# A change to a kernel

A Trainium2 kernel in raw Bass. Each change is traced through the code before it is run; then its result is given, and at the end why.

## The inputs

The reference program's inputs, by name, type and shape:

~~~text
x: float32 [32, 128, 128]
ctx_2048: float32 [32, 128, 256]
mask_BxS2_fk1: float32 [32, 128]
L0_xattn_W_src: float32 [256, 256]
L0_xattn_b_src: float32 [256]
L0_xattn_W_tgt: float32 [128, 128]
L0_xattn_b_tgt: float32 [128]
L0_xattn_W_out: float32 [128, 256]
L0_xattn_b_out: float32 [128]
L0_ffn_gate_w: float32 [8, 128]
L0_ffn_gate_b: float32 [8]
L0_ffn_w0: float32 [8, 256, 128]
L0_ffn_b0: float32 [8, 256]
L0_ffn_w1: float32 [8, 256, 128]
L0_ffn_b1: float32 [8, 256]
L0_ffn_w2: float32 [8, 128, 256]
L0_ffn_b2: float32 [8, 128]
~~~

## The kernel

This version passes the check below. Parts that the changes do not touch are left out, as marked.

~~~python
from contextlib import ExitStack
import concourse.bass as bass
from concourse import mybir
F32 = mybir.dt.float32
BF16 = mybir.dt.bfloat16
I32 = mybir.dt.int32
ALU = mybir.AluOpType
ACT = mybir.ActivationFunctionType
AX_X = mybir.AxisListType.X
P = 128
B, T, D, DS = 32, 128, 128, 256
HEADS, HD = 8, 16
HALF = HEADS // 2
# ... lines 14 to 37 stand in the diff
        engine.wait_ge(sem, count)
def live(b):
    return not isinstance(b, int) or 0 <= b < B
def stand(engine, waits_over):
# ... lines 42 to 48 stand in the diff
        def sem(name):
            return stack.enter_context(nc.semaphore(name))
        xres = sb("xres", [P, B, D])
        rows = sb("rows", [P, B, TOPK, RC])
        ctx = sb("ctx", [P, 4, 2, T])
        wat = sb("wat", [P, W_COLS])
        w01s = sb("w01s", [P, E * 2 * H])
        w2s = sb("w2s", [P, E * 2 * D])
        bias3 = sb("bias3", [P, BIASES], BF16)
# ... lines 58 to 63 stand in the diff
        keyb = sb("keyb", [P, B])
        gbias = sb("gbias", [P, E])
        con = sb("con", [P, C_COLS])
        idsb = sb("idsb", [P, B * TOPK], I32)
        ident_b = sb("ident_b", [P, P], BF16)
        tri_b = sb("tri_b", [P, P], BF16)
# ... lines 70 to 76 stand in the diff
        mv1 = sb("mv1", [P, 4, 2])
        ve1 = sb("ve1", [P, 4])
        rs1 = sb("rs1", [P, 4])
        st2 = sb("st2", [P, 2, 6])
        mv2 = sb("mv2", [P, 4, 2])
# ... lines 82 to 100 left out
        logits = sb("logits", [P, B, E])
        top = sb("top", [P, 2, GB])
        first = sb("first", [P, 2, GB])
        eqs = sb("eqs", [P, GB, E])
        hot = sb("hot", [P, 2, GB, E])
        lower = sb("lower", [P, GB, E])
# ... lines 107 to 113 stand in the diff
        rowinc = sb("rowinc", [P, E])
        counts = sb("counts", [P, 2 * E])
        place = sb("place", [P, E])
# ... lines 117 to 133 stand in the diff
        sorted_rows = nc.dram_tensor("sorted_rows", (TILES * P, RC), F32, kind="Internal").ap()
        expert_out = nc.dram_tensor("expert_out", (B * T * TOPK, D), F32, kind="Internal").ap()
        bank = [stack.enter_context(nc.psum_tensor(f"bank{i}", [P, 512], F32)) for i in range(8)]
        BK_XT, BK_KQ, BK_MAX, BK_SC, BK_PV, BK_TAIL = 0, 1, 2, 4, 6, 7
        ld_x = [sem(f"ld_x{i}") for i in range(4)]
        ld_w = sem("ld_w")
        ld_con = sem("ld_con")
        ld_small = sem("ld_small")
        ld_bias = sem("ld_bias")
        ld_mask = sem("ld_mask")
        ld_ew = sem("ld_ew")
        ld_ctx = [sem(f"ld_ctx{i}") for i in range(4)]
        blanked = sem("blanked")
        blank_ready = sem("blank_ready")
        bias_rows = sem("bias_rows")
        waits_over = sem("waits_over")
        su = sem("setup_vector")
        sg = sem("setup_gpsimd")
        pe_a, pe_b, pe_c, pe_d0, pe_d1, pe_e = (sem(f"pe_{k}") for k in (
            "xn_transposed", "kq", "v", "max0", "max1", "shift_transposed"))
        pe_f0, pe_f1, pe_g, pe_h, pe_i, pe_j, pe_k = (sem(f"pe_{k}") for k in (
            "scores0", "scores1", "weighted", "upd_transposed", "proj", "x2_transposed", "logits"))
        act_exp0, act_exp1, act_xnT, act_x2T, act_updT, act_v = (sem(f"act_{k}") for k in (
            "exp0", "exp1", "xnT", "x2T", "updT", "v"))
        dve_bn1, dve_agg1, dve_xn, dve_max, dve_mh, dve_mneg, dve_mT = (sem(f"dve_{k}") for k in (
            "bn1", "agg1", "xn", "max", "shift_high", "shift", "mT"))
        dve_k, dve_q, dve_rs, dve_upd, dve_x1, dve_bn2, dve_agg2, dve_x2n, dve_logit = (
            sem(f"dve_{k}") for k in ("k", "q", "rsum", "upd", "x1", "bn2", "agg2", "x2n", "logit"))
        pool_v1, pool_rs1, pool_v2, pool_rs2, pool_hm = (sem(f"pool_{k}") for k in (
            "var1", "rstd1", "var2", "rstd2", "headmask"))
        act_kq, act_rows = sem("act_kq_bf16"), sem("act_rows")
# ... lines 165 to 179 stand in the diff
                for u in range(U):
                    step(base + u, u)
        def run_attention(engine, step, after=None):
            for n in range(-4, U):
                step(n, n % U)
# ... lines 185 to 193 left out
        def _(sp):
            sp.dma_start(xres[:, 0:8, :], x[0:8].rearrange("b t d -> t b d")).then_inc(ld_x[0], 16)
            sp.dma_start(con[:], consts).then_inc(ld_con, 16)
            sp.dma_start(wat[:], w_attn).then_inc(ld_w, 16)
            def step(n, u):
                b = n + 4
                if live(b):
                    need(sp, pe_c, b - 3)
                    sp.dma_start(ctx[:, u], ctxT[bass.ds(b, 1)].rearrange("b p c s -> p (b c) s")).then_inc(
                        ld_ctx[u], 16)
            for n in range(-4, 0):
                step(n, n % U)
            for i in range(1, 4):
                sp.dma_start(xres[:, 8 * i:8 * i + 8, :],
# ... lines 208 to 213 stand in the diff
            def load_tile(i, r, q):
                need(sp, y_sent[r], 16 * q)
                sp.dma_start(xs[:, r, :], sorted_rows[bass.ds(i * P, P), :]).then_inc(ld_xs[r], 16)
            pairs = expert_out.rearrange("(b t k) d -> b t (k d)", b=B, k=TOPK)
            def load_pair(b, r):
# ... lines 219 to 245 stand in the diff
            act.dma_start(colsb[:], cols).then_inc(ld_small, 16)
            act.dma_start(gbias[:], gate_b.partition_broadcast(P)).then_inc(ld_small, 16)
            act.dma_start(idsb[:], ids).then_inc(ld_small, 16)
            act.dma_start(bias_f[:], biases).then_inc(ld_bias, 16)
            act.dma_start(maskr[:], mask_row.partition_broadcast(P)).then_inc(ld_mask, 16)
            act.wait_ge(su, 5)
            act.wait_ge(sg, 5)
            for k in range(3):
                act.dma_start(bias3[k:k + 1, :], bias_p[:, k, :]).then_inc(bias_rows, 16)
            act.wait_ge(blank_ready, 2)
            act.dma_start(sorted_rows.rearrange("(i p) c -> p i c", p=P),
                          blank[:].rearrange("p (i c) -> p i c", i=1).to_broadcast([P, TILES, RC])).then_inc(blanked, 16)
            act.wait_ge(su, 9)
            def step(n, u):
                if live(n):
                    p = u % 2
                    for half, (scored, done) in enumerate(((pe_f0, act_exp0), (pe_f1, act_exp1))):
                        need(act, scored, n + 1)
                        need(act, pe_g, n - 1)
                        stand(act, waits_over)
                        nc.scalar.activation(
                            attn[:, p, HALF * half:HALF * half + HALF, :],
                            bank[BK_SC + half][:].rearrange("p (h t) -> p h t", h=HALF), ACT.Exp,
                            bias=keyb[:, bass.ds(n, 1)], scale=HD ** -0.5).then_inc(done, 1)
# ... lines 270 to 273 left out
                if live(n - 2):
                    p = u % 2
                    need(act, dve_x2n, n - 1)
                    src = x2n[:, p, :].rearrange("p (o d) -> p o d", o=1).to_broadcast([P, TOPK, D])
                    nc.scalar.copy(rows[:, bass.ds(n - 2, 1), :, 0:D].rearrange("p b k d -> p (b k) d"),
                                   src).then_inc(act_rows, 1)
                if live(n - 1):
# ... lines 281 to 283 left out
                    nc.scalar.copy(updT[:, p, :], bank[BK_TAIL][:, 0:T]).then_inc(act_updT, 1)
                if live(n + 1):
# ... lines 286 to 288 left out
                    stand(act, waits_over)
                    nc.scalar.activation(vaug[:, p, :, 0:HD],
                                         bank[BK_PV][:, 0:D].rearrange("p (h d) -> p h d", h=HEADS),
                                         ACT.Identity, scale=colsb[:, bass.ds(n + 3, 1)]).then_inc(act_v, 1)
                if live(n + 2):
# ... lines 294 to 298 left out
                    nc.scalar.copy(q4b[:, p], q4[:, p]).then_inc(act_kq, 1)
            def transposed(n, u):
                if live(n + 2):
# ... lines 302 to 304 left out
                    nc.scalar.copy(xnT[:, r, :], bank[BK_XT][:, 0:T]).then_inc(act_xnT, 1)
                if live(n - 2):
                    p = u % 2
                    need(act, pe_j, n - 1)
                    need(act, pe_k, n - 3)
# ... lines 310 to 350 stand in the diff
        def _(pool):
            nc.gpsimd.memset(blank[:], 0.0).then_inc(blank_ready, 1)
            pool.wait_ge(blank_ready, 1)
            nc.gpsimd.memset(blank[:, D:D + 1].bitcast(I32), NOWHERE).then_inc(blank_ready, 1)
            nc.gpsimd.memset(bias3[:], 0.0).then_inc(sg, 1)
            nc.gpsimd.memset(mhalf[:], -0.5).then_inc(sg, 1)
            nc.gpsimd.memset(ones_b[:], 1.0).then_inc(sg, 1)
            nc.gpsimd.memset(mneg[:], 0.0).then_inc(sg, 1)
            nc.gpsimd.memset(vaug[:], 1.0).then_inc(sg, 1)
            nc.gpsimd.memset(onesf[:], 1.0).then_inc(sg, 1)
# ... lines 361 to 364 left out
            def rstd(done, v, agg, mv, ve, rs, c, r):
                need(pool, agg, c)
                stand(pool, waits_over)
                nc.gpsimd.tensor_scalar(ve[:, r:r + 1], mv[:, r, 1:2], EPS, None, ALU.add).then_inc(v, 1)
# ... lines 369 to 371 left out
            def step(n, u):
# ... lines 373 to 375 left out
                if live(n + 3):
                    need(pool, dve_q, n + 2)
                    stand(pool, waits_over)
                    mrow = maskr[:, bass.ds((n + 3) * T, T)].rearrange("p (o t) -> p o t", o=1)
                    nc.gpsimd.tensor_tensor(headmask[:, (u + 1) % 2], mrow.to_broadcast([P, HALF, T]), patt,
                                            ALU.mult).then_inc(pool_hm, 1)
# ... lines 382 to 411 stand in the diff
                nc.gpsimd.indirect_dma_start(
                    out=expert_out,
# ... lines 414 to 420 stand in the diff
            for i in range(TILES // R * R, TILES):
                send_y(i, i % R)
        @block.vector
        def _(dve):
            dve.wait_ge(ld_bias, 16)
            nc.vector.tensor_copy(bias_p[:, 0, :], bias_f[:]).then_inc(su, 1)
            dve.wait_ge(su, 1)
            nc.vector.tensor_tensor(bias_r[:, 0, :], bias_f[:], bias_p[:, 0, :], ALU.subtract).then_inc(su, 1)
# ... lines 429 to 431 left out
            nc.vector.tensor_tensor(bias_r[:, 1, :], bias_r[:, 0, :], bias_p[:, 1, :], ALU.subtract).then_inc(su, 1)
# ... lines 433 to 437 left out
            nc.vector.tensor_copy(row0_b[:], con[:, C_ROW0:C_ROW0 + 1].to_broadcast([P, P])).then_inc(su, 1)
# ... lines 439 to 441 left out
            nc.vector.tensor_scalar(maskb[:], maskr[:], 0.0, FAR, ALU.is_equal, ALU.mult).then_inc(su, 1)
            dve.wait_ge(ld_small, 48)
            nc.vector.tensor_scalar(keyb[:], colsb[:, 2:2 + B], 0.0, FAR, ALU.is_equal, ALU.mult).then_inc(su, 1)
# ... lines 445 to 448 left out
            def stats(b, v, bn, st):
                stand(dve, waits_over)
# ... lines 451 to 456 left out
            def step(n, u):
# ... lines 458 to 472 left out
                if live(n + 1):
                    for half, scored in enumerate((pe_d0, pe_d1)):
                        need(dve, scored, n + 2)
                        last = nc.vector.tensor_reduce(nmax[:, p1, HALF * half:HALF * half + HALF],
# ... lines 477 to 501 left out
                if live(n + 2):
# ... lines 503 to 505 left out
                    for half in range(2):
                        s = slice(64 * half, 64 * half + 64)
                        last = nc.vector.scalar_tensor_tensor(
                            kz[s, p2, half, :], bank[BK_KQ][s, 0:T], colsb[s, 0:1],
                            maskr[s, bass.ds((n + 2) * T, T)], ALU.add, ALU.mult)
                    last.then_inc(dve_k, 1)
                    need(dve, pool_hm, n + 3)
                    q = bank[BK_KQ][:, T:2 * T].rearrange("p (o t) -> p o t", o=1).to_broadcast([P, HALF, T])
                    nc.vector.scalar_tensor_tensor(q4[:, p2], q, colsb[:, 1:2], headmask[:, p2], ALU.add,
                                                   ALU.mult).then_inc(dve_q, 1)
                if live(n - 1):
# ... lines 517 to 519 left out
                    nc.vector.tensor_scalar(x2n[:, p1, :], batch(n - 1), mv2[:, s_1, 0:1], rs2[:, s_1:s_1 + 1],
                                            ALU.subtract, ALU.mult).then_inc(dve_x2n, 1)
                pv = bank[BK_PV][:, 0:HEADS * (HD + 1)].rearrange("p (h d) -> p h d", h=HEADS)
                if live(n):
                    need(dve, pe_g, n + 1)
                    nc.vector.reciprocal(rsum[:, p, :], pv[:, :, HD]).then_inc(dve_rs, 1)
                    need(dve, dve_rs, n + 1)
                    need(dve, pe_h, n - 1)
                    nc.vector.tensor_tensor(upd[:, p, :].rearrange("p (h d) -> p h d", h=HEADS), pv[:, :, 0:HD],
                                            rsum[:, p, :].rearrange("p (h o) -> p h o", o=1).to_broadcast(
                                                [P, HEADS, HD]), ALU.mult).then_inc(dve_upd, 1)
            steps = [0]
            def link(instruction):
                steps[0] += 1
                instruction.then_inc(route, 1)
# ... lines 535 to 561 stand in the diff
                nc.vector.tensor_copy(counts[:], src[:, 0:2 * E]).then_inc(counts_read, 1)
                dve.wait_ge(counts_read, g + 1)
                link(nc.vector.tensor_scalar(tiles_f[:], counts[:, E:2 * E], float(P - 1), None, ALU.add))
                link(nc.vector.tensor_copy(cnt_i[:], tiles_f[:]))
                link(nc.vector.tensor_scalar(cnt_i[:], cnt_i[:], P.bit_length() - 1, None, ALU.logical_shift_right))
                link(nc.vector.tensor_copy(tiles_f[:], cnt_i[:]))
                link(nc.vector.tensor_tensor_scan(tiles_inc[:], onesf[:, 0:E], tiles_f[:], 0.0, ALU.mult, ALU.add))
                link(nc.vector.tensor_tensor(place[:], tiles_inc[:], tiles_f[:], ALU.subtract))
                link(nc.vector.scalar_tensor_tensor(place[:], place[:], float(P), counts[:, 0:E], ALU.mult, ALU.add))
# ... lines 571 to 592 stand in the diff
                if n == ROUTE + 1:
                    choose(0, 1)
                    count(0)
                if n == ROUTE + 2:
# ... lines 597 to 606 left out
            loop_steps(dve, step, U, ROUTE)
            for n in range(ROUTE, ROUTE + U):
                step(n, n % U)
                after(n)
# ... lines 611 to 660 stand in the diff
            ident = con[:, C_IDENT:C_IDENT + P]
            pe.wait_ge(ld_con, 16)
            pe.wait_ge(ld_w, 16)
            pe.wait_ge(bias_rows, 48)
            pe.wait_ge(sg, 7)
            pe.wait_ge(su, 7)
            def mm(o, lhsT, rhs, start=True, stop=True):
                return nc.tensor.matmul(o, lhsT, rhs, start=start, stop=stop)
            def step(n, u):
# ... lines 670 to 673 left out
                if live(n + 2):
                    need(pe, dve_xn, n + 3)
                    need(pe, act_xnT, n + 2)
                    if isinstance(n, int) and n == ROUTE + 3:
                        pe.wait_ge(counts_read, 1)
                    nc.tensor.transpose(bank[BK_XT][:, 0:T], xn[:, u % 2, :], ident).then_inc(pe_a, 1)
                if live(n - 2):
                    need(pe, dve_x2n, n - 1)
                    need(pe, dve_mT, upto(n + 1))
                    nc.tensor.transpose(bank[BK_TAIL][:, 0:T], x2n[:, u % 2, :], ident).then_inc(pe_j, 1)
                if live(n):
                    scores(n, u, 1)
                if live(n - 2):
                    need(pe, act_x2T, n - 1)
                    mm(bank[BK_TAIL][:, 0:E], x2T[:, u % 2, :], wat[:, WG:WG + E]).then_inc(pe_k, 1)
                if live(n + 1):
# ... lines 690 to 692 left out
                    for half, done in enumerate((pe_d0, pe_d1)):
                        dst = bank[BK_MAX + half]
# ... lines 695 to 697 left out
                        for j in range(HALF):
                            last = mm(dst[:, j * T:j * T + T], q4b[:, p, j, :], kb[:, p, half, :], start=False,
# ... lines 700 to 705 left out
                if live(n + 1):
# ... lines 707 to 711 left out
                    dst = bank[BK_PV][:, 0:D]
# ... lines 713 to 715 left out
                if live(n - 1):
                    dst = bank[BK_TAIL][:, 0:D]
# ... lines 718 to 742 left out
            def weighted(n, p, half):
                need(pe, (act_exp0, act_exp1)[half], n + 1)
                for h in range(HALF * half, HALF * half + HALF):
                    last = mm(bank[BK_PV][:, h * (HD + 1):(h + 1) * (HD + 1)], attn[:, p, h, :], vaug[:, p, h, :])
                if half == 1:
                    last.then_inc(pe_g, 1)
            def scores(n, u, half):
                p = u % 2
                dst = bank[BK_SC + half]
# ... lines 752 to 755 left out
                for j in range(HALF):
                    last = mm(dst[:, j * T:j * T + T], sel_b[:, HALF * half + j, :], mT[:, p, :], start=False, stop=j == HALF - 1)
                last.then_inc((pe_f0, pe_f1)[half], 1)
            def count(g, dst):
                pe.wait_ge(counts_in, g + 1)
                mm(dst[:, 0:E], tri_b[:], rowsum_b[:])
                mm(dst[:, E:2 * E], ones_b[:], rowsum_b[:]).then_inc(counted, 1)
            def after(n):
                if n == ROUTE + 2:
# ... lines 765 to 817 stand in the diff
    import concourse.bacc as bacc
    from concourse.bass_utils import run_bass_kernel_spmd
    def get(name):
        return np.asarray(inputs[name])
    def c(a):
        return np.ascontiguousarray(a)
    x, context, mask = get("x"), get("ctx_2048"), get("mask_BxS2_fk1")
    w_src, w_tgt, w_out = get("L0_xattn_W_src"), get("L0_xattn_W_tgt"), get("L0_xattn_W_out")
    b_src = get("L0_xattn_b_src")
    ctxT = c(context.transpose(0, 2, 1).reshape(B, 2, P, T).transpose(0, 2, 1, 3))
    wkT, wvT = w_src[:D].T.reshape(2, P, D), w_src[D:].T.reshape(2, P, D)
    woT = w_out.T.reshape(2, P, D)
# ... lines 830 to 837 stand in the diff
    consts = np.zeros((P, C_COLS), np.float32)
    consts[:, C_IDENT:C_IDENT + P] = np.eye(P)
    consts[:, C_TRI:C_TRI + P] = p[:, None] < p[None, :]
    consts[:, C_PATT:C_PATT + HALF] = (p % 64 // HD)[:, None] == np.arange(HALF)[None, :]
    consts[:, C_SEL:C_SEL + HEADS] = (p // 64 * HALF + p % HALF)[:, None] == np.arange(HEADS)[None, :]
    consts[:, C_ROW0] = p == 0
    consts[:, C_REV:C_REV + E] = E - np.arange(E)[None, :]
    consts[:, C_TILE:C_TILE + GT] = np.arange(GT)[None, :]
# ... lines 846 to 852 stand in the diff
    handles = {k: nc.dram_tensor(k, v.shape, mybir.dt.from_np(v.dtype), kind="ExternalInput").ap()
               for k, v in arrays.items()}
    out = nc.dram_tensor("out", (B, T, D), F32, kind="ExternalOutput").ap()
    build(nc, *handles.values(), out)
    r = run_bass_kernel_spmd(nc, [arrays], core_ids=[0])
    return r.results[0]["out"]
~~~

## The check

Each version is built for the chip and then run in the instruction-level simulator with its race detector on. The run must end, and the outputs must be finite and agree with the reference within bounds. A version can fail by a data race, a semaphore race, a deadlock, NaN or inf, wrong values, a read of memory that it has not written, or a refusal by the build. The simulator fills memory that was never written with NaN and refuses most reads of bytes that still belong to an earlier tile. The race detector takes semaphore waits and drains, with what follows from them, as order. Queue order serves between TensorE's matmuls and transposes, except in the row-tile case below; on another engine it does not order a compute instruction's write after an earlier compute instruction's read, whatever the distance. It also counts as data races, when nothing orders them, two engines on one PSUM bank and 32-partition quadrant, reads included; two matmuls from different row tiles of one tiling mode into one bank and quadrant; and two Pool instructions in which different Q7 cores both read or both write the same 16 partitions, the cores being counted from each operand's start partition. A wait on an engine's compute instruction covers its earlier compute instructions. Most reads of SBUF or PSUM bytes last written under another tensor's name are refused, padding included.

## Change 1, to the kernel above

~~~diff
--- before.py
+++ after.py
@@ -14,24 +14,27 @@
 E, H, TOPK = 8, 256, 2
 EPS = 1e-5
 FAR = -1.0e30
-GROUPS = 2
-GB = B // GROUPS
-GT = GB * T * TOPK // P + E - 1
-TILES = GROUPS * GT
+GROUPS = ((0, 19), (19, 13))
+GB = max(size for _, size in GROUPS)
+GTILES = [size * T * TOPK // P + E - 1 for _, size in GROUPS]
+GT = max(GTILES)
+TILES = sum(GTILES)
 RC = D + 2
 NOWHERE = 1 << 20
 U = 4
 R = 8
-ROUTE = GB + U
+ROUTE = 20
 COMBINE = 7
-assert GB == 2 * R and GT < (COMBINE - 1) * R and COMBINE * R + GB < TILES
-assert ROUTE % U == 0 and B % U == 0
+TURNS_SENT = -(-(TOPK * GROUPS[1][1] + 5) // R)
+PREP = 4
+assert GTILES[0] < (COMBINE - 1) * R and COMBINE * R + 2 + GROUPS[0][1] <= TILES and PREP < R
+assert ROUTE % U == 0 and B % U == 0 and ROUTE - 2 >= GROUPS[0][1] - 1
 WK, WV, WQ, WO, WG = 0, 2 * D, 4 * D, 5 * D, 7 * D
 W_COLS = 7 * D + E
 C_IDENT, C_TRI, C_PATT, C_SEL = 0, P, 2 * P, 2 * P + HALF
 C_ROW0, C_REV, C_TILE = C_SEL + HEADS, C_SEL + HEADS + 1, C_SEL + HEADS + 1 + E
 C_COLS = C_TILE + GT
-BV, BO, B01, B2 = 0, D, 2 * D, 2 * D + E * 2 * H
+BV, BO, B2 = 0, D, 2 * D
 BIASES = B2 + E * D
 def need(engine, sem, count):
     if not isinstance(count, int) or count > 0:
@@ -42,7 +45,7 @@
     engine.sem_inc(waits_over, 1)
 def upto(count):
     return min(count, B) if isinstance(count, int) else count
-def build(nc, x, ctxT, w_attn, cols, mask_row, gate_b, biases, w01, w2, consts, ids, out):
+def build(nc, x, ctxT, w_attn, cols, mask_row, gate_b, biases, b01, w01, w2, consts, ids, out):
     with ExitStack() as stack:
         def sb(name, shape, dt=F32):
             return stack.enter_context(nc.sbuf_tensor(name, shape, dt))
@@ -58,6 +61,7 @@
         bias_f = sb("bias_f", [P, BIASES // P])
         bias_r = sb("bias_r", [P, 2, BIASES // P])
         bias_p = sb("bias_p", [P, 3, BIASES // P], BF16)
+        b01s = sb("b01s", [P, E * 4])
         colsb = sb("colsb", [P, 2 + B])
         maskr = sb("maskr", [P, B * T])
         maskb = sb("maskb", [P, B * T], BF16)
@@ -70,7 +74,7 @@
         ones_b = sb("ones_b", [P, P], BF16)
         row0_b = sb("row0_b", [P, P], BF16)
         sel_b = sb("sel_b", [P, HEADS, P], BF16)
-        onesf = sb("onesf", [P, P])
+        onesf = sb("onesf", [P, E * GB])
         mhalf = sb("mhalf", [P, 1])
         blank = sb("blank", [P, RC])
         st1 = sb("st1", [P, 2, 6])
@@ -107,7 +111,7 @@
         gap = sb("gap", [P, GB])
         gexp = sb("gexp", [P, GB])
         gden = sb("gden", [P, GB])
-        picked = sb("picked", [P, E, GB])
+        picked = sb("picked", [P, E * GB])
         running = sb("running", [P, E * GB])
         rowsum = sb("rowsum", [P, E])
         rowsum_b = sb("rowsum_b", [P, E], BF16)
@@ -117,17 +121,17 @@
         cnt_i = sb("cnt_i", [P, E], I32)
         tiles_f = sb("tiles_f", [P, E])
         tiles_inc = sb("tiles_inc", [P, E])
-        posn = sb("posn", [P, E, GB])
+        posn = sb("posn", [P, E * GB])
         prod = sb("prod", [P, GB, E])
         dest_f = sb("dest_f", [P, 2, GB])
-        dest_i = sb("dest_i", [P, GROUPS, 2, GB], I32)
+        dest_i = sb("dest_i", [P, 2, B], I32)
         tcmp = sb("tcmp", [P, GT, E])
         texp = sb("texp", [P, GT])
         tile_expert = sb("tile_expert", [P, TILES], I32)
         xs = sb("xs", [P, R, RC])
         exT = sb("exT", [P, 2, P])
-        silu = sb("silu", [P, 2, H])
-        hid = sb("hid", [P, 2, H])
+        wbuf = sb("wbuf", [P, 2, 4, P])
+        silu = sb("silu", [P, 2, 2, P])
         hidT = sb("hidT", [P, 2, 2, P])
         ys = sb("ys", [P, R, D])
         yb = sb("yb", [P, R, TOPK, D])
@@ -165,15 +169,17 @@
         route = sem("route_step")
         gap_ready, gexp_ready = sem("gap_ready"), sem("gexp_ready")
         counts_in, counted, counts_read, routed = (sem(k) for k in ("counts_in", "counted", "counts_read", "routed"))
-        sent = [sem(f"rows_sent{g}") for g in range(GROUPS)]
+        sent = [sem(f"rows_sent{g}") for g in range(len(GROUPS))]
         ld_xs = [sem(f"ld_tile{i}") for i in range(R)]
         y_sent = [sem(f"y_sent{i}") for i in range(R)]
-        pe_T, pe_H, pe_A, pe_Y = (sem(f"pe_{k}") for k in ("tile_transposed", "hidden", "hid_transposed", "y"))
-        act_exT, act_silu = sem("act_exT"), sem("act_silu")
-        dve_hid, dve_hidT, dve_y = sem("dve_hid"), sem("dve_hidT"), sem("dve_y")
+        pe_T, pe_H1, pe_H0, pe_Y = (sem(f"pe_{k}") for k in ("tile_transposed", "hidden1", "hidden0", "y"))
+        act_exT, act_silu, act_w = sem("act_exT"), sem("act_silu"), sem("act_w")
+        dve_hid, dve_w, dve_y = sem("dve_hid"), sem("dve_w"), sem("dve_y")
         ld_yb = [sem(f"ld_yb{i}") for i in range(R)]
         dve_y0, dve_out, st_out = sem("dve_y0"), sem("dve_out"), sem("st_out")
         block = stack.enter_context(nc.Block())
+        def expert(engine, i):
+            return engine.value_load(tile_expert[0:1, bass.ds(i, 1)], min_val=0, max_val=E - 1)
         def loop_steps(engine, step, lo, hi):
             with engine.Fori(lo // U, hi // U) as q:
                 base = engine.snap(q * U)
@@ -208,6 +214,7 @@
                              x[8 * i:8 * i + 8].rearrange("b t d -> t b d")).then_inc(ld_x[i], 16)
             for n in range(0, 4):
                 step(n, n % U)
+            sp.dma_start(b01s[:], b01).then_inc(ld_ew, 16)
             sp.dma_start(w01s[:], w01).then_inc(ld_ew, 16)
             sp.dma_start(w2s[:], w2).then_inc(ld_ew, 16)
             loop_steps(sp, step, 4, B - 4)
@@ -219,27 +226,33 @@
                 need(sp, dve_out, b - (R - 1))
                 sp.dma_start(yb[:, r].rearrange("p k d -> p (k d)"),
                              pairs[bass.ds(b, 1)].rearrange("b t c -> (b t) c")).then_inc(ld_yb[r], 16)
-            sp.wait_ge(sent[0], 16 * TOPK * GB)
+            def load_tiles(lo, hi, combining=False):
+                i = lo
+                while i < hi:
+                    if i % R or i + R > hi or combining:
+                        load_tile(i, i % R, i // R)
+                        b = i - COMBINE * R
+                        if combining and b < GROUPS[0][1]:
+                            load_pair(b, b % R)
+                        i += 1
+                    else:
+                        with sp.Fori(i // R, hi // R) as q:
+                            for r in range(R):
+                                load_tile(q * R + r, r, q)
+                        i = hi // R * R
+            sp.wait_ge(sent[0], 16 * TOPK * GROUPS[0][1])
             sp.wait_ge(blanked, 16)
             for i in range(R):
                 load_tile(i, i, 0)
-            with sp.Fori(1, GT // R) as q:
-                for r in range(R):
-                    load_tile(q * R + r, r, q)
-            sp.wait_ge(sent[1], 16 * TOPK * GB)
-            with sp.Fori(GT // R, COMBINE) as q:
-                for r in range(R):
-                    load_tile(q * R + r, r, q)
+            load_tiles(R, GTILES[0])
+            sp.wait_ge(sent[1], 16 * TOPK * GROUPS[1][1])
+            load_tiles(GTILES[0], COMBINE * R)
             for r in range(R):
-                sp.wait_ge(y_sent[r], 16 * len(range(r, GT, R)))
-            for i in range(COMBINE * R, COMBINE * R + GB):
-                load_tile(i, i % R, i // R)
-                load_pair(i - COMBINE * R, i % R)
-            for i in range(COMBINE * R + GB, TILES):
-                load_tile(i, i % R, i // R)
+                sp.wait_ge(y_sent[r], 16 * len(range(r, GTILES[0], R)))
+            load_tiles(COMBINE * R, TILES, combining=True)
             for r in range(R):
                 sp.wait_ge(y_sent[r], 16 * len(range(r, TILES, R)))
-            for b in range(GB, B):
+            for b in range(GROUPS[1][0], B):
                 load_pair(b, b % R)
         @block.scalar
         def _(act):
@@ -310,41 +323,62 @@
                     nc.scalar.copy(x2T[:, p, :], bank[BK_TAIL][:, 0:T]).then_inc(act_x2T, 1)
             def weigh(g):
                 act.wait_ge(gap_ready, g + 1)
-                nc.scalar.activation(gexp[:], gap[:], ACT.Exp).then_inc(gexp_ready, 1)
+                size = GROUPS[g][1]
+                nc.scalar.activation(gexp[:, 0:size], gap[:, 0:size], ACT.Exp).then_inc(gexp_ready, 1)
             def after(n):
                 if n == ROUTE + 2:
                     weigh(0)
             run_attention(act, step, after)
             def tile_T(i, p):
                 need(act, pe_T, i + 1)
-                need(act, pe_H, i - 1)
-                nc.scalar.copy(exT[:, p, :], bank[BK_XT][:, 0:P]).then_inc(act_exT, 1)
+                need(act, pe_H0, i - 1)
+                nc.scalar.copy(exT[:, p, :], bank[(BK_XT, BK_TAIL)[p]][:, 0:P]).then_inc(act_exT, 1)
+            def tile_w(i, p):
+                need(act, pe_H0, i - 1)
+                stand(act, waits_over)
+                e = expert(act, i)
+                nc.scalar.copy(wbuf[:, p, 2:4, :].rearrange("p c h -> p (c h)"),
+                               w01s[:, bass.ds(e * (2 * H) + H, H)]).then_inc(act_w, 1)
             def tile_silu(i, p):
-                need(act, pe_H, i + 1)
+                need(act, pe_H1, i + 1)
                 need(act, dve_hid, i - 1)
-                nc.scalar.activation(silu[:, p, :], bank[BK_MAX + p][:, H:2 * H], ACT.Silu).then_inc(act_silu, 1)
+                stand(act, waits_over)
+                e = expert(act, i)
+                for c in range(2):
+                    last = nc.scalar.activation(silu[:, p, c, :], bank[BK_MAX + p][:, c * P:c * P + P], ACT.Silu,
+                                                bias=b01s[:, bass.ds(e * 4 + (2 + c), 1)])
+                last.then_inc(act_silu, 1)
+            def tile_step(i, p):
+                tile_silu(i, p)
+                if not isinstance(i, int) or i + 2 < TILES:
+                    tile_T(i + 2, p)
+                    tile_w(i + 2, p)
             def store(b):
                 act.wait_ge(dve_out, b + 1)
                 act.dma_start(out[b], xres[:, b, :]).then_inc(st_out, 16)
-            tile_T(0, 0)
-            tile_T(1, 1)
-            weigh(1)
+            act.wait_ge(routed, 1)
+            act.wait_ge(ld_ew, 48)
             for i in range(2):
-                tile_silu(i, i)
-                tile_T(i + 2, i)
-            with act.Fori(1, COMBINE * R // 2) as q:
-                base = act.snap(q * 2)
-                for p in range(2):
-                    tile_silu(base + p, p)
-                    tile_T(base + (p + 2), p)
+                tile_T(i, i)
+                tile_w(i, i)
+            for i in range(R):
+                tile_step(i, i % 2)
+                if i == PREP - 1:
+                    weigh(1)
+            def tile_turns(lo, hi):
+                with act.Fori(lo * R // 2, hi * R // 2) as q:
+                    base = act.snap(q * 2)
+                    for p in range(2):
+                        tile_step(base + p, p)
+            tile_turns(1, GTILES[0] // R - 1)
+            act.wait_ge(routed, 2)
+            tile_turns(GTILES[0] // R - 1, COMBINE)
             for i in range(COMBINE * R, TILES):
-                tile_silu(i, i % 2)
-                if i + 2 < TILES:
-                    tile_T(i + 2, i % 2)
+                tile_step(i, i % 2)
                 b = i - COMBINE * R - 2
-                if 0 <= b < GB:
+                if 0 <= b < GROUPS[0][1]:
                     store(b)
-            for b in range(GB, B):
+            for b in range(GROUPS[0][1], B):
                 store(b)
             act.wait_ge(st_out, 16 * B)
         @block.gpsimd
@@ -382,30 +416,26 @@
                 if live(n - 1):
                     need(pool, dve_x2n, n - 4)
                     rstd(pool_rs2, pool_v2, dve_agg2, mv2, ve2, rs2, n, (u - 1) % 4)
-            def send(g, b):
-                for k in range(TOPK):
-                    nc.gpsimd.indirect_dma_start(
-                        out=sorted_rows,
-                        out_offset=bass.IndirectOffsetOnAxis(ap=dest_i[:, g, k, b - g * GB:b - g * GB + 1], axis=0),
-                        in_=rows[:, b, k, :], in_offset=None,
-                        bounds_check=TILES * P - 1, oob_is_err=False).then_inc(sent[g], 16)
+            def send(g, b, k):
+                nc.gpsimd.indirect_dma_start(
+                    out=sorted_rows,
+                    out_offset=bass.IndirectOffsetOnAxis(ap=dest_i[:, k, b:b + 1], axis=0),
+                    in_=rows[:, b, k, :], in_offset=None,
+                    bounds_check=TILES * P - 1, oob_is_err=False).then_inc(sent[g], 16)
             for n in range(-4, U):
                 step(n, n % U)
             loop_steps(pool, step, U, ROUTE + U)
-            waiting = list(range(GB))
+            waiting = [(b, k) for b in range(GROUPS[0][1]) for k in range(TOPK)]
+            per_step = -(-len(waiting) // (B + 3 - ROUTE - U))
             for n in range(ROUTE + U, B + 3):
                 step(n, n % U)
                 if n == ROUTE + U:
                     pool.wait_ge(blanked, 16)
                     pool.wait_ge(routed, 1)
-                    pool.wait_ge(act_rows, GB)
-                for b in waiting[:2]:
-                    send(0, b)
-                waiting = waiting[2:]
-            pool.wait_ge(routed, 2)
-            pool.wait_ge(act_rows, B)
-            for b in range(GB, B):
-                send(1, b)
+                    pool.wait_ge(act_rows, GROUPS[0][1])
+                for b, k in waiting[:per_step]:
+                    send(0, b, k)
+                waiting = waiting[per_step:]
             def send_y(i, r):
                 need(pool, dve_y, i + 1)
                 stand(pool, waits_over)
@@ -414,7 +444,21 @@
                     out_offset=bass.IndirectOffsetOnAxis(ap=xs[:, r, D:D + 1].bitcast(I32), axis=0),
                     in_=ys[:, r, :], in_offset=None,
                     bounds_check=B * T * TOPK - 1, oob_is_err=False).then_inc(y_sent[r], 16)
-            with pool.Fori(0, TILES // R) as q:
+            def send_some(i):
+                pair = i - PREP - 1
+                if pair < TOPK * GROUPS[1][1]:
+                    send(1, GROUPS[1][0] + pair // TOPK, pair % TOPK)
+            for i in range(R):
+                if i == PREP + 1:
+                    pool.wait_ge(act_rows, B)
+                    pool.wait_ge(routed, 2)
+                send_y(i, i)
+                if i > PREP:
+                    send_some(i)
+            for i in range(R, TURNS_SENT * R):
+                send_y(i, i % R)
+                send_some(i)
+            with pool.Fori(TURNS_SENT, TILES // R) as q:
                 base = pool.snap(q * R)
                 for r in range(R):
                     send_y(base + r, r)
@@ -535,27 +579,38 @@
                 dve.wait_ge(route, steps[0])
             def wide(ap, shape, where):
                 return ap.rearrange(where, o=1).to_broadcast(shape)
-            rev = con[:, C_REV:C_REV + E].rearrange("p (o e) -> p o e", o=1).to_broadcast([P, GB, E])
-            pk = picked[:].rearrange("p e b -> p (e b)")
+            def of_group(g):
+                lo, size = GROUPS[g]
+                return slice(lo, lo + size), size
             def choose(g, k):
-                src = lower[:] if k else logits[:, GB * g:GB * g + GB, :]
+                members, size = of_group(g)
+                shape = [P, size, E]
+                rev = con[:, C_REV:C_REV + E].rearrange("p (o e) -> p o e", o=1).to_broadcast(shape)
+                src = lower[:, 0:size] if k else logits[:, members, :]
                 if k == 0:
-                    dve.wait_ge(dve_logit, GB * (g + 1))
-                link(nc.vector.tensor_reduce(top[:, k, :], src, AX_X, ALU.max))
-                link(nc.vector.tensor_tensor(eqs[:], src, wide(top[:, k, :], [P, GB, E], "p (b o) -> p b o"),
+                    dve.wait_ge(dve_logit, members.stop)
+                eq, best, which = eqs[:, 0:size], top[:, k, 0:size], first[:, k, 0:size]
+                link(nc.vector.tensor_reduce(best, src, AX_X, ALU.max))
+                link(nc.vector.tensor_tensor(eq, src, wide(best, shape, "p (b o) -> p b o"), ALU.is_equal))
+                link(nc.vector.tensor_tensor(eq, eq, rev, ALU.mult))
+                link(nc.vector.tensor_reduce(which, eq, AX_X, ALU.max))
+                link(nc.vector.tensor_tensor(hot[:, k, 0:size], wide(which, shape, "p (b o) -> p b o"), rev,
                                              ALU.is_equal))
-                link(nc.vector.tensor_tensor(eqs[:], eqs[:], rev, ALU.mult))
-                link(nc.vector.tensor_reduce(first[:, k, :], eqs[:], AX_X, ALU.max))
-                link(nc.vector.tensor_tensor(hot[:, k], wide(first[:, k, :], [P, GB, E], "p (b o) -> p b o"),
-                                             rev, ALU.is_equal))
                 if k == 0:
-                    link(nc.vector.scalar_tensor_tensor(lower[:], hot[:, 0], -3.0e38, src, ALU.mult, ALU.add))
+                    link(nc.vector.scalar_tensor_tensor(lower[:, 0:size], hot[:, 0, 0:size], -3.0e38, src, ALU.mult,
+                                                        ALU.add))
             def count(g):
-                nc.vector.tensor_tensor(gap[:], top[:, 1, :], top[:, 0, :], ALU.subtract).then_inc(gap_ready, 1)
-                link(nc.vector.tensor_tensor(picked[:].rearrange("p e b -> p b e"), hot[:, 0], hot[:, 1], ALU.add))
-                link(nc.vector.tensor_reduce(rowsum[:], picked[:], AX_X, ALU.add))
+                size = of_group(g)[1]
+                nc.vector.tensor_tensor(gap[:, 0:size], top[:, 1, 0:size], top[:, 0, 0:size], ALU.subtract).then_inc(
+                    gap_ready, 1)
+                pk = picked[:, 0:E * size]
+                by_expert = pk.rearrange("p (e b) -> p e b", e=E)
+                link(nc.vector.tensor_tensor(pk.rearrange("p (e b) -> p b e", e=E), hot[:, 0, 0:size],
+                                             hot[:, 1, 0:size], ALU.add))
+                link(nc.vector.tensor_reduce(rowsum[:], by_expert, AX_X, ALU.add))
                 nc.vector.tensor_copy(rowsum_b[:], rowsum[:]).then_inc(counts_in, 1)
-                link(nc.vector.tensor_tensor_scan(running[:], onesf[:, 0:E * GB], pk, 0.0, ALU.mult, ALU.add))
+                link(nc.vector.tensor_tensor_scan(running[:, 0:E * size], onesf[:, 0:E * size], pk, 0.0, ALU.mult,
+                                                  ALU.add))
                 link(nc.vector.tensor_tensor_scan(rowinc[:], onesf[:, 0:E], rowsum[:], 0.0, ALU.mult, ALU.add))
             def read_counts(g, src):
                 dve.wait_ge(counted, g + 1)
@@ -571,22 +626,33 @@
                 link(nc.vector.tensor_tensor(place[:], place[:], rowinc[:], ALU.subtract))
                 link(nc.vector.tensor_tensor(place[:], place[:], rowsum[:], ALU.add))
             def route_rows(g):
-                link(nc.vector.tensor_tensor(posn[:].rearrange("p e b -> p (e b)"), running[:], pk, ALU.subtract))
-                link(nc.vector.tensor_tensor(posn[:], posn[:], wide(place[:], [P, E, GB], "p (e o) -> p e o"), ALU.add))
+                members, size = of_group(g)
+                first_tile = sum(GTILES[:g])
+                pos = posn[:, 0:E * size]
+                by_expert = pos.rearrange("p (e b) -> p e b", e=E)
+                link(nc.vector.tensor_tensor(pos, running[:, 0:E * size], picked[:, 0:E * size], ALU.subtract))
+                link(nc.vector.tensor_tensor(by_expert, by_expert, wide(place[:], [P, E, size], "p (e o) -> p e o"),
+                                             ALU.add))
                 for k in range(TOPK):
-                    link(nc.vector.tensor_tensor(prod[:], hot[:, k], posn[:].rearrange("p e b -> p b e"), ALU.mult))
-                    link(nc.vector.tensor_reduce(dest_f[:, k, :], prod[:], AX_X, ALU.add))
-                link(nc.vector.tensor_scalar(dest_i[:, g], dest_f[:], float(g * GT * P), None, ALU.add))
+                    link(nc.vector.tensor_tensor(prod[:, 0:size], hot[:, k, 0:size],
+                                                 pos.rearrange("p (e b) -> p b e", e=E), ALU.mult))
+                    link(nc.vector.tensor_reduce(dest_f[:, k, 0:size], prod[:, 0:size], AX_X, ALU.add))
+                link(nc.vector.tensor_scalar(dest_i[:, :, members], dest_f[:, :, 0:size], float(first_tile * P), None,
+                                             ALU.add))
+                tiles = GTILES[g]
+                shape = [P, tiles, E]
                 link(nc.vector.tensor_tensor(
-                    tcmp[:], tiles_inc[:].rearrange("p (o e) -> p o e", o=1).to_broadcast([P, GT, E]),
-                    wide(con[:, C_TILE:C_TILE + GT], [P, GT, E], "p (i o) -> p i o"), ALU.is_le))
-                link(nc.vector.tensor_reduce(texp[:], tcmp[:], AX_X, ALU.add))
-                link(nc.vector.tensor_scalar(tile_expert[:, GT * g:GT * g + GT], texp[:], float(E - 1), None, ALU.min))
+                    tcmp[:, 0:tiles], tiles_inc[:].rearrange("p (o e) -> p o e", o=1).to_broadcast(shape),
+                    wide(con[:, C_TILE:C_TILE + tiles], shape, "p (i o) -> p i o"), ALU.is_le))
+                link(nc.vector.tensor_reduce(texp[:, 0:tiles], tcmp[:, 0:tiles], AX_X, ALU.add))
+                link(nc.vector.tensor_scalar(tile_expert[:, first_tile:first_tile + tiles], texp[:, 0:tiles],
+                                             float(E - 1), None, ALU.min))
                 dve.wait_ge(gexp_ready, g + 1)
-                link(nc.vector.tensor_scalar(gden[:], gexp[:], 1.0, None, ALU.add))
-                weight = rows[:, GB * g:GB * g + GB, :, D + 1]
-                link(nc.vector.reciprocal(weight[:, :, 0], gden[:]))
-                nc.vector.tensor_tensor(weight[:, :, 1], gexp[:], weight[:, :, 0], ALU.mult).then_inc(routed, 1)
+                link(nc.vector.tensor_scalar(gden[:, 0:size], gexp[:, 0:size], 1.0, None, ALU.add))
+                weight = rows[:, members, :, D + 1]
+                link(nc.vector.reciprocal(weight[:, :, 0], gden[:, 0:size]))
+                nc.vector.tensor_tensor(weight[:, :, 1], gexp[:, 0:size], weight[:, :, 0], ALU.mult).then_inc(
+                    routed, 1)
             def after(n):
                 if n == ROUTE:
                     choose(0, 0)
@@ -611,50 +677,62 @@
             loop_steps(dve, step, ROUTE + U, B - U)
             for n in range(B - U, B + 3):
                 step(n, n % U)
-            for k in range(TOPK):
-                choose(1, k)
-            count(1)
-            def tile_hidT(i, p):
-                need(dve, pe_A, i + 1)
+            def tile_w(i, p):
+                need(dve, pe_H0, i - 1)
+                e = expert(dve, i)
+                nc.vector.tensor_copy(wbuf[:, p, 0:2, :].rearrange("p c h -> p (c h)"),
+                                      w01s[:, bass.ds(e * (2 * H), H)]).then_inc(dve_w, 1)
+            def tile_hid(i, p):
+                need(dve, act_silu, i + 1)
+                need(dve, pe_H0, i + 1)
                 need(dve, pe_Y, i - 1)
-                nc.vector.tensor_copy(hidT[:, p], bank[BK_KQ][:, 0:2 * P].rearrange("p (c t) -> p c t", c=2)).then_inc(
-                    dve_hidT, 1)
+                stand(dve, waits_over)
+                e = expert(dve, i)
+                for c in range(2):
+                    last = nc.vector.scalar_tensor_tensor(
+                        hidT[:, p, c, :], bank[BK_SC + p][:, c * P:c * P + P], b01s[:, bass.ds(e * 4 + c, 1)],
+                        silu[:, p, c, :], ALU.add, ALU.mult)
+                last.then_inc(dve_hid, 1)
             def tile_y(i, r, q):
                 need(dve, pe_Y, i + 1)
                 need(dve, y_sent[r], 16 * q)
-                nc.vector.tensor_scalar(ys[:, r, :], bank[BK_PV][:, 0:D], xs[:, r, D + 1:D + 2], None,
+                nc.vector.tensor_scalar(ys[:, r, :], bank[(BK_KQ, BK_PV)[r % 2]][:, 0:D], xs[:, r, D + 1:D + 2], None,
                                         ALU.mult).then_inc(dve_y, 1)
-            def tile_hid(i, p):
-                need(dve, act_silu, i + 1)
-                need(dve, pe_A, i - 1)
-                nc.vector.tensor_tensor(hid[:, p, :], bank[BK_MAX + p][:, 0:H], silu[:, p, :], ALU.mult).then_inc(
-                    dve_hid, 1)
             def tile_step(i, r, q, qy):
-                if not isinstance(i, int) or i >= 2:
-                    tile_hidT(i - 2, r % 2)
-                    tile_y(i - 2, (r - 2) % R, qy)
-                if not isinstance(i, int) or i < TILES:
+                static = isinstance(i, int)
+                if not static or i < TILES:
                     tile_hid(i, r % 2)
+                if not static or i >= 1:
+                    tile_y(i - 1, (r - 1) % R, qy)
+                if not static or i + 2 < TILES:
+                    tile_w(i + 2, r % 2)
             def combine(b, r, q):
                 dve.wait_ge(ld_yb[r], 16 * (q + 1))
                 nc.vector.tensor_tensor(batch(b), batch(b), yb[:, r, 0, :], ALU.add).then_inc(dve_y0, 1)
                 dve.wait_ge(dve_y0, b + 1)
                 nc.vector.tensor_tensor(batch(b), batch(b), yb[:, r, 1, :], ALU.add).then_inc(dve_out, 1)
+            dve.wait_ge(ld_ew, 48)
+            for i in range(2):
+                tile_w(i, i)
             for i in range(R):
                 tile_step(i, i, 0, 0)
-                if i == 1:
+                if i < TOPK:
+                    choose(1, i)
+                if i == PREP - 2:
+                    count(1)
+                if i == PREP - 1:
                     read_counts(1, bank[BK_TAIL])
-                if i == 2:
+                if i == PREP:
                     route_rows(1)
             with dve.Fori(1, COMBINE) as q:
                 for r in range(R):
-                    tile_step(q * R + r, r, q, q - 1 if r < 2 else q)
-            for i in range(COMBINE * R, TILES + 2):
-                tile_step(i, i % R, i // R, (i - 2) // R)
+                    tile_step(q * R + r, r, q, q - 1 if r < 1 else q)
+            for i in range(COMBINE * R, TILES + 1):
+                tile_step(i, i % R, i // R, (i - 1) // R)
                 b = i - COMBINE * R - 2
-                if 0 <= b < GB:
+                if 0 <= b < GROUPS[0][1]:
                     combine(b, b % R, b // R)
-            for b in range(GB, B):
+            for b in range(GROUPS[0][1], B):
                 combine(b, b % R, b // R)
         @block.tensor
         def _(pe):
@@ -765,53 +843,59 @@
                     pe.wait_ge(act_xnT, n + 3)
                     count(0, bank[BK_XT])
             run_attention(pe, step, after)
-            def expert(i):
-                return pe.value_load(tile_expert[0:1, bass.ds(i, 1)], min_val=0, max_val=E - 1)
             def tile_T(i, r, q):
                 need(pe, ld_xs[r], (q + 1) * 16)
-                need(pe, act_exT, i)
-                nc.tensor.transpose(bank[BK_XT][:, 0:P], xs[:, r, 0:D], ident).then_inc(pe_T, 1)
-            def tile_H(i, p, e):
+                need(pe, act_exT, i - 1)
+                nc.tensor.transpose(bank[(BK_XT, BK_TAIL)[r % 2]][:, 0:P], xs[:, r, 0:D], ident).then_inc(pe_T, 1)
+            def tile_H(i, p):
                 need(pe, act_exT, i + 1)
+                need(pe, act_w, i + 1)
+                need(pe, act_silu, i - 1)
+                for c in range(2):
+                    last = mm(bank[BK_MAX + p][:, c * P:c * P + P], wbuf[:, p, 2 + c, :], exT[:, p, :])
+                last.then_inc(pe_H1, 1)
+                need(pe, dve_w, i + 1)
                 need(pe, dve_hid, i - 1)
-                dst = bank[BK_MAX + p][:]
-                mm(dst, exT[:, p, :], w01s[:, bass.ds(e * (2 * H), 2 * H)], stop=False)
-                mm(dst, ones_b[:], bias3[:, bass.ds(e * (2 * H) + B01, 2 * H)], start=False).then_inc(pe_H, 1)
-            def tile_A(i, p):
+                for c in range(2):
+                    last = mm(bank[BK_SC + p][:, c * P:c * P + P], wbuf[:, p, c, :], exT[:, p, :])
+                last.then_inc(pe_H0, 1)
+            def tile_Y(i, p):
                 need(pe, dve_hid, i + 1)
-                need(pe, dve_hidT, i)
-                for c in range(2):
-                    last = nc.tensor.transpose(bank[BK_KQ][:, c * P:c * P + P], hid[:, p, c * P:c * P + P], ident)
-                last.then_inc(pe_A, 1)
-            def tile_Y(i, p, e):
-                need(pe, dve_hidT, i + 1)
-                need(pe, dve_y, i)
-                dst = bank[BK_PV][:, 0:D]
+                need(pe, dve_y, i - 1)
+                e = expert(pe, i)
+                dst = bank[(BK_KQ, BK_PV)[p]][:, 0:D]
                 for c in range(2):
                     mm(dst, hidT[:, p, c, :], w2s[:, bass.ds(e * (2 * D) + c * D, D)], start=c == 0, stop=False)
                 mm(dst, ones_b[:], bias3[:, bass.ds(e * D + B2, D)], start=False).then_inc(pe_Y, 1)
-            def tile_step(i, r, q, ahead=True):
+            def tile_step(i, r, q):
                 static = isinstance(i, int)
-                if not static or i >= 2:
-                    tile_A(i - 2, r % 2)
                 if not static or i < TILES:
-                    tile_H(i, r % 2, expert(i))
-                if not static or i >= 2:
-                    tile_Y(i - 2, r % 2, expert(i - 2))
+                    tile_H(i, r % 2)
+                if not static or i >= 1:
+                    tile_Y(i - 1, (r - 1) % 2)
                 if not static or i + 2 < TILES:
+                    if static and i == PREP - 1:
+                        pe.wait_ge(counts_read, 2)
                     tile_T(i + 2, (r + 2) % R, q if r < R - 2 else q + 1)
-            pe.wait_ge(ld_ew, 32)
+            pe.wait_ge(ld_ew, 48)
+            pe.wait_ge(routed, 1)
+            pe.wait_ge(dve_logit, B)
+            pe.wait_ge(dve_upd, B)
             tile_T(0, 0, 0)
             tile_T(1, 1, 0)
             for i in range(R):
                 tile_step(i, i, 0)
-                if i == 0:
+                if i == PREP - 2:
+                    pe.wait_ge(act_exT, i + 2)
                     count(1, bank[BK_TAIL])
+            def tile_turns(lo, hi):
+                with pe.Fori(lo, hi) as q:
+                    for r in range(R):
+                        tile_step(q * R + r, r, q)
+            tile_turns(1, GTILES[0] // R)
             pe.wait_ge(routed, 2)
-            with pe.Fori(1, TILES // R) as q:
-                for r in range(R):
-                    tile_step(q * R + r, r, q)
-            for i in range(TILES // R * R, TILES + 2):
+            tile_turns(GTILES[0] // R, TILES // R)
+            for i in range(TILES // R * R, TILES + 1):
                 tile_step(i, i % R, i // R)
 def kernel(**inputs):
     import numpy as np
@@ -830,8 +914,8 @@
     w_attn = c(np.concatenate([wkT[0], wkT[1], wvT[0], wvT[1], w_tgt.T, woT[0], woT[1], get("L0_ffn_gate_w").T], 1))
     cols = c(np.concatenate([b_src[:D, None], get("L0_xattn_b_tgt")[:, None], mask.T], 1))
     biases = c(np.concatenate([b_src[D:], get("L0_xattn_b_out"),
-                               np.concatenate([get("L0_ffn_b0"), get("L0_ffn_b1")], 1).reshape(-1),
                                get("L0_ffn_b2").reshape(-1)]).reshape(P, BIASES // P))
+    b01 = c(np.stack([get("L0_ffn_b0"), get("L0_ffn_b1")], 1).reshape(E, 2, 2, P).transpose(3, 0, 1, 2).reshape(P, E * 4))
     w01 = c(np.concatenate([get("L0_ffn_w0"), get("L0_ffn_w1")], 1).transpose(2, 0, 1).reshape(P, E * 2 * H))
     w2 = c(get("L0_ffn_w2").reshape(E, D, 2, P).transpose(3, 0, 2, 1).reshape(P, E * 2 * D))
     p = np.arange(P)
@@ -846,7 +930,7 @@
     token = (np.arange(B)[None, :, None] * T + p[:, None, None]) * TOPK + np.arange(TOPK)[None, None, :]
     arrays = {
         "x": c(x), "ctxT": ctxT, "w_attn": w_attn, "cols": cols, "mask_row": c(mask.reshape(1, -1)[0]),
-        "gate_b": c(get("L0_ffn_gate_b")), "biases": biases, "w01": w01, "w2": w2, "consts": consts,
+        "gate_b": c(get("L0_ffn_gate_b")), "biases": biases, "b01": b01, "w01": w01, "w2": w2, "consts": consts,
         "ids": c(token.reshape(P, B * TOPK).astype(np.int32)),
     }
     nc = bacc.Bacc("TRN2", target_bir_lowering=False, num_devices=1)
~~~

### Trace

1. The hunks in order.
 - Constants: `GROUPS = ((0, 19), (19, 13))`, so `GB` = 19, `GTILES` = [45, 33], `GT` = 45, `TILES` = 78 (before: 2 x 39 = 78). `ROUTE` stays 20, `PREP` = 4, `TURNS_SENT` = ceil(31/8) = 4. `BIASES` falls from 5376 to 1280.
 - Buffers: `b01s`, `wbuf` are new, `hid` goes; `onesf`, `picked`, `posn`, `dest_i`, `silu` change shape.
 - Semaphores: `pe_H1`, `pe_H0`, `act_w`, `dve_w` replace `pe_H`, `pe_A`, `dve_hidT`.
 - SP: `b01s` load, `load_tiles`, new bounds.
 - ACT: `tile_w`, biased `tile_silu`, `weigh(1)` after tile 3, stores.
 - Pool: `send(g, b, k)`, group 1 sends mixed into `send_y`.
 - DVE: routing sized by group, group 1 routing inside the first tiles, `tile_w`, fused `tile_hid`.
 - PE: hidden computed transposed; banks 0/7, 2/3, 4/5, 1/6 alternate; `count(1)` after tile 2.
 - Host: `b01` array, shorter `biases`.

2. Asserts: 45 < 48; 56+2+19 = 77 <= 78; 4 < 8; 18 >= 18. All hold. Space: `bias3` loses 8192 bytes per partition and `hid` 2048; `wbuf` adds 4096, the rest well under 2 KiB. The total shrinks.

3. Does `choose(0, 0)` after step 20 hang on `dve.wait_ge(dve_logit, 19)`, a wait on DVE's own work? The logit read is in left-out lines, but the printed ones place it. PE step n writes logits of batch n-2 to `BK_TAIL`, then `dst = bank[BK_TAIL][:, 0:D]` of batch n-1 over the same columns. DVE step n writes x2n of n-1, which needs that projection, so the logit of n-2 must be read by then. Step 20 thus covers batch 18, count 19. No hang.

4. Group 0 sends: 38 pairs, `per_step` = ceil(38/11) = 4 over n = 24..34, 44 slots. `act_rows` >= 19 is reached at ACT step 20 (batch n-2). `sent[0]` totals 16*38, which is SP's wait. Closed.

5. Group 1 routing against the tile pipeline, as a possible deadlock. DVE finishes `tile_step(2)` from PE's H(2), Y(1) and ACT's silu(2), then `count(1)` raises `counts_in` to 2. PE, after its own `tile_step(2)`, waits `act_exT` >= 4 (ACT copies tile 3 in step 1), then `counts_in` >= 2. PE step 3 does H(3), Y(2), then waits `counts_read` >= 2. DVE step 3 needs only H(3), Y(2), silu(3), all earlier than that wait, and then `read_counts(1, ...)`. PE goes on with T(5). ACT, held in T(5), then runs `weigh(1)`, with `gap_ready` = 2 already raised. DVE step 4 takes silu(4), then `route_rows(1)` takes `gexp_ready` = 2. Pool sends tiles 0..4 before waiting `routed` >= 2. Only the first eight loaded tiles are needed, so there is no cycle.

6. Bank 7 in that window: T(3) is copied out (`act_exT` >= 4) before the counts; DVE reads after `counted`; T(5) is written after `counts_read` >= 2. Ordered. `rowsum_b` is rewritten after DVE's wait on `counted` >= 1, `gap` after `gexp_ready` >= 1, and `gexp` by ACT after `gap_ready` >= 2, whose instruction covers DVE's earlier reads.

7. Steady pipeline, tile i, p = i%2.
 - `wbuf[p]`, `exT[p]`: rewritten after `pe_H0` >= i-1, tile i-2's last reader; H0 follows H1.
 - Banks 2/3: PE waits `act_silu` >= i-1. Banks 4/5: `dve_hid` >= i-1. Banks 1/6: `dve_y` >= i-1. Banks 0/7: `act_exT` >= i-1.
 - `silu[p]`: `dve_hid` >= i-1. `hidT[p]`: `pe_Y` >= i-1.
 - PE H(i) needs `act_w` and `dve_w` = i+1, both issued in step i-2 and asking for `pe_H0` >= i-1.
 No two engines meet on one bank and no cycle appears. In the DVE loop at r = 0, slot 7 and bank (1,6)[1] match tile 8q-1, and `qy` = q-1 counts its earlier sends.

8. First use after attention: PE waits `dve_logit` >= B and `dve_upd` >= B, covering DVE's reads of banks 1, 2, 3, 6, 7. For banks 4/5, `weighted` waited for both exps of batch 31. For bank 0, counts were read before step 23's transpose (`counts_read` >= 1), and the last xn copy feeds batch 31's projections. Closed.

9. `tile_expert` reads: ACT waits `routed` >= 1; `tile_turns(1, 4)` covers i = 8..31 and reads up to 33; the wait for 2 follows, and index 45 is read at i = 43. PE waits for 2 before i = 40. DVE wrote under `link`, whose `dve.wait_ge(route, steps[0])` answers the Trainium skill's VectorE warning that the drain does not protect a same-engine read. `b01s` and `w01s` are read by ACT and DVE after `ld_ew` >= 48, the total of three loads.

10. Values and operands. H1 uses `wbuf[..., 2 + c, :]`, columns H:2H, which is w1, with bias index e*4+2+c; `b01` is laid out [p, e, which, c], so that is b1 at c*128+p. H0 takes w0 with e*4+c. `hidT` = (h0 + b0) * silu, already [hidden, token] for `tile_Y`. The fused DVE instruction has one PSUM tensor and one in SBUF; the Trainium skill's PSUM page allows one PSUM tensor input. Its register-addressed scalar column is new on DVE; ACT's `keyb[:, bass.ds(n, 1)]` is of the same form, but the Trainium skill does not say for DVE. Two `start` matmuls share a bank in disjoint columns with nothing accumulated afterwards, so clearing the bits costs no data.

11. Routing shapes: `onesf` has 152 columns, all set, and the `running` scan uses 8*19 or 8*13. `tcmp` and `con` cover 45 tiles. `dest_i` for group 1 is columns 19..31; group 0 sends have ended by then through `sent[0]`, the loads, PE and DVE. Destinations start at 45*128.

12. SP bounds: tiles 8..39 looped, 40..44 static; then the wait for `sent[1]` = 416; 45..47 static, 48..55 looped. Pool sends 26 pairs at i = 5..30, needing only tiles up to 32, so tile 45's wait is met. The wait `16 * len(range(r, GTILES[0], R))` comes before pairs 0..18; each slot's sends are serial through its reload, so no later increment can stand in. Pair 18 is loaded at i = 74 and combined and stored at i = 76, within both loops. Pairs 19..31 follow all `y_sent`. Pool's loops 0..31, 32..71, 72..77 cover every tile.

13. Host order: `b01` sits between `biases` and `w01` in both the dict and `build`. 1280/128 = 10 columns divides evenly, and `B2` = 256 matches the new concatenation.

14. Weighing: no fault found. The riskiest new access is the count matmul into bank 7 amid the odd tiles' transposes, closed by `pe.wait_ge(act_exT, i + 2)` and `pe.wait_ge(counts_read, 2)`. What remains open is builder acceptance of DVE's register-addressed scalar and its extra value loads. The forecast is a pass.

Verdict before the run: it passes the check (chance of passing: 84 in 100).

### Result

The version passed the check.

## Why change 1 passed

A near version deadlocked:

~~~text
DeadlockException: Deadlock detected!
simulate(): machine quiescent with 17 timeline(s) still parked — deadlock:
  core 0 I-2866: parked on SemWait { wait: SyncWait { sync_type: semaphore, id: 206, ant_name: Some("dve_out"), wait_mode: sem_ge_imm, wait_value: Some(21), wait_reg: None }, receive_overhead_ns: 4 }
  core 0 I-366: parked on SemWait { wait: SyncWait { sync_type: semaphore, id: 206, ant_name: Some("dve_out"), wait_mode: sem_ge_imm, wait_value: Some(20), wait_reg: None }, receive_overhead_ns: 0 }
[cut]
~~~

From that version to this one:

~~~diff
--- before.py
+++ after.py
@@ -28,5 +28,5 @@
 TURNS_SENT = -(-(TOPK * GROUPS[1][1] + 5) // R)
 PREP = 4
-assert GTILES[0] < (COMBINE - 1) * R and COMBINE * R + GROUPS[0][1] < TILES and PREP < R
+assert GTILES[0] < (COMBINE - 1) * R and COMBINE * R + 2 + GROUPS[0][1] <= TILES and PREP < R
 assert ROUTE % U == 0 and B % U == 0 and ROUTE - 2 >= GROUPS[0][1] - 1
 WK, WV, WQ, WO, WG = 0, 2 * D, 4 * D, 5 * D, 7 * D
@@ -379,5 +379,5 @@
                 if 0 <= b < GROUPS[0][1]:
                     store(b)
-            for b in range(TILES - COMBINE * R - 2, B):
+            for b in range(GROUPS[0][1], B):
                 store(b)
             act.wait_ge(st_out, 16 * B)
@@ -733,5 +733,5 @@
                 if 0 <= b < GROUPS[0][1]:
                     combine(b, b % R, b // R)
-            for b in range(TILES + 1 - COMBINE * R - 2, B):
+            for b in range(GROUPS[0][1], B):
                 combine(b, b % R, b // R)
         @block.tensor
~~~

The place most easily broken is the hand-over between the overlapped combine steps and the tail loops. On DVE, i = 56..78 gives b = -2..20, but `if 0 <= b < GROUPS[0][1]:` stops at 18. On ACT, i = 56..77 gives b up to 19, stopped at 18 too. Both tails must therefore start at 19, and `for b in range(GROUPS[0][1], B):` does so on both engines.

The near version took the tail's start from the tile count: 78 - 56 - 2 = 20 on ACT, 78 + 1 - 56 - 2 = 21 on DVE. DVE skipped batches 19 and 20. After 19 combines, `combine(21)` raises `dve_y0` to 20 and waits for 22, its own later increments, so `dve_out` stays at 19. That DVE wait lies in the cut part of the message, so it is likely rather than shown.

The two printed waits fit: `store(20)` waits for `dve_out` 21, and `load_pair(27)` waits for 27 - 7 = 20. The rule comes from the code: counts such as `dve.wait_ge(dve_y0, b + 1)` assume every batch is combined once, in order.

The trace in hindsight. The forecast was right. Step 12 came nearest the real risk: it recounted pair 18 (loaded at i = 74, combined and stored at i = 76) and placed SP's pairs 19..31 after all `y_sent`. It never took up where the DVE and ACT tails begin, so the line that prevents the near version's deadlock was not quoted. Step 3's count of 19 logits rested partly on left-out lines. Step 14's doubt about build acceptance of DVE's register-addressed scalar and value loads is settled for the build and the simulator; a chip was not run.

To carry over. When a loop guarded by a group size hands its remaining batches to a tail loop, and the group size changes, check on every engine that the tail starts at the guard's bound: waits of the form `b + 1` hang if a batch is skipped.
